# A change to a kernel

A Trainium2 kernel in Tile for eight cores. Each change is traced through the code before it is run; then its result is given, and at the end why.

## The inputs

From the reference program:

~~~python
kernel_name = 'mk_sandwich_d1_jaxref_r4_190b6e'
_drawn_inputs = setup_float32
def setup_float32(seed: int=0):
    np.random.seed(seed)
    _w = jnp.asarray
    def _L0_attn_setup():
        import jax, jax.numpy as jnp
        import numpy as np
        H = 16
        def rotate_half(x):
            x1 = x[..., ::2]
            x2 = x[..., 1::2]
            return jnp.concatenate((-x2, x1), axis=-1)
        def rope_cache(n, hd):
            freqs = 10000.0 ** (-jnp.arange(0, hd, 2, dtype=jnp.float32) / hd)
            angles = jnp.arange(n, dtype=jnp.float32)[:, None] * freqs
            sin = jnp.sin(angles)
            cos = jnp.cos(angles)
            sin = jnp.stack([sin, sin], axis=-1).reshape(n, hd)
            cos = jnp.stack([cos, cos], axis=-1).reshape(n, hd)
            return (sin, cos)
        key = jax.random.key(0)
        k1, k2, k3 = jax.random.split(key, 3)
        dim, inner = (256, 256)
        x = jax.random.normal(k1, (2, 512, dim), dtype=jnp.float32)
        w_qkv = jax.random.normal(k2, (dim, 3 * inner), dtype=jnp.float32) * dim ** (-0.5)
        w_out = jax.random.normal(k3, (inner, dim), dtype=jnp.float32) * inner ** (-0.5)
        b_out = jnp.zeros((dim,), dtype=jnp.float32)
        return {'x': x, 'w_qkv': w_qkv, 'w_out': w_out, 'b_out': b_out}
    _L0_attn_in = _L0_attn_setup()
    def _L0_ffn_setup():
        import jax, jax.numpy as jnp
        import numpy as np
        TOP_K = 2
        key = jax.random.key(0)
        ks = jax.random.split(key, 7)
        B, L, D, H, E, S = (2, 512, 256, 128, 16, 512)
        s = lambda fan_in: (1.0 / np.sqrt(fan_in)).astype(np.float32)
        return {'x': jax.random.normal(ks[0], (B, L, D), jnp.float32), 'gate_w': jax.random.normal(ks[1], (E, D), jnp.float32) * s(D), 'w1': jax.random.normal(ks[2], (E, H, D), jnp.float32) * s(D), 'w2': jax.random.normal(ks[3], (E, D, H), jnp.float32) * s(H), 'sfc1': jax.random.normal(ks[4], (S, D), jnp.float32) * s(D), 'sfc2': jax.random.normal(ks[5], (S, D), jnp.float32) * s(D), 'sfc3': jax.random.normal(ks[6], (D, S), jnp.float32) * s(S)}
    _L0_ffn_in = _L0_ffn_setup()
    _d = {'L0_attn_x': _L0_attn_in['x'], 'L0_attn_w_qkv': _L0_attn_in['w_qkv'], 'L0_attn_w_out': _L0_attn_in['w_out'], 'L0_attn_b_out': _L0_attn_in['b_out'], 'L0_ffn_gate_w': _L0_ffn_in['gate_w'], 'L0_ffn_w1': _L0_ffn_in['w1'], 'L0_ffn_w2': _L0_ffn_in['w2'], 'L0_ffn_sfc1': _L0_ffn_in['sfc1'], 'L0_ffn_sfc2': _L0_ffn_in['sfc2'], 'L0_ffn_sfc3': _L0_ffn_in['sfc3']}
    _x0 = _d['L0_attn_x']
    _d['L0_attn_x'] = jax.random.normal(jax.random.fold_in(jax.random.key(0), 1), (8, 512, 256), dtype=_x0.dtype)
    del _x0
    return _d
def setup_float32(seed=0):
    import zlib
    import numpy as np
    out = dict(_drawn_inputs(seed))
    spreads = {'L0_attn_b_out': (0.0, 0.1)}
    factors = {}
    for name, (base, spread) in spreads.items():
        noise = np.random.default_rng([zlib.crc32(name.encode()), seed]).standard_normal(out[name].shape)
        drawn = base * np.exp(spread * noise) if base else spread * noise
        out[name] = jnp.asarray(drawn.astype(out[name].dtype))
    for name, factor in factors.items():
        out[name] = (out[name] * factor).astype(out[name].dtype)
    return out
def setup_inputs():
    return {k: jnp.asarray(v).astype(jnp.bfloat16) for k, v in setup_float32(0).items()}
~~~

## The kernel

This version passes the check below.

~~~python
import numpy as np
import ml_dtypes
import concourse.bass as bass
import concourse.tile as tile
from concourse import mybir
from concourse.kernels.custom_comms.mesh import tile_mesh_allgather_device
BF = mybir.dt.bfloat16
F32 = mybir.dt.float32
I32 = mybir.dt.int32
ALU = mybir.AluOpType
ACT = mybir.ActivationFunctionType
AX = mybir.AxisListType
GROUPS = [list(range(8))]
N, D, H, HD, E = 512, 256, 16, 16, 16
EPS = 1e-5
SCALE = float(HD**-0.5)
SAFE = 60.0
def input_shard_spec():
    c8 = ("core_a", "core_b", "hbm")
    return {
        "L0_attn_x": (c8, None, None),
        "L0_ffn_w1": (c8, None, None),
        "L0_ffn_w2": (c8, None, None),
        "L0_ffn_sfc1": (("core_a", "core_b"), "hbm"),
        "L0_ffn_sfc2": (("core_a", "core_b"), "hbm"),
        "L0_ffn_sfc3": ("hbm", ("core_a", "core_b")),
    }
def _tables():
    freqs = 10000.0 ** (-np.arange(0, HD, 2, dtype=np.float32) / HD)
    pos = np.arange(N).reshape(128, 4).T.reshape(-1)
    ang = pos.astype(np.float32)[:, None] * freqs
    sin = np.repeat(np.sin(ang), 2, axis=1)
    cos = np.repeat(np.cos(ang), 2, axis=1)
    src = np.zeros(HD, dtype=int)
    sgn = np.zeros(HD, dtype=np.float32)
    for d in range(HD):
        if d < HD // 2:
            src[d], sgn[d] = 2 * d + 1, -1.0
        else:
            src[d], sgn[d] = 2 * (d - HD // 2), 1.0
    tcos = np.zeros((128, N), np.float32)
    tsin = np.zeros((128, N), np.float32)
    s1 = np.zeros((2, 128, 128), np.float32)
    s2 = np.zeros((2, 128, 128), np.float32)
    for g in range(8):
        for d in range(HD):
            tcos[g * 16 + d] = cos[:, d]
            tsin[g * 16 + src[d]] = sgn[d] * sin[:, d]
            s1[g // 4, g * 16 + d, (g % 4) * 32 + d] = 1.0
            s2[g // 4, g * 16 + src[d], (g % 4) * 32 + d] = 1.0
    ident = np.eye(128, dtype=np.float32)
    e0 = np.zeros((128, 128), np.float32)
    e0[0] = 1.0
    blk = np.zeros((128, 4, 16), np.float32)
    msk = np.zeros((128, 8), np.float32)
    for g in range(4):
        msk[32 * g : 32 * g + 16, g] = 1.0
        msk[32 * g + 16, 4 + g] = 1.0
        for j in range(4):
            blk[32 * g : 32 * g + 16, j, 4 * j + g] = 1.0
    big = np.concatenate(
        [ident, tcos, tsin, s1[0], s1[1], s2[0], s2[1], e0, blk.reshape(128, 64)], axis=1
    )
    return np.ascontiguousarray(big).astype(ml_dtypes.bfloat16), np.concatenate([msk, ident], axis=1)
def kernel(tc, ins, outs):
    nc = tc.nc
    x, wqkv, wout, bout = (ins["L0_attn_" + k] for k in ("x", "w_qkv", "w_out", "b_out"))
    gw, w1, w2, sf1, sf2, sf3 = (ins["L0_ffn_" + k] for k in ("gate_w", "w1", "w2", "sfc1", "sfc2", "sfc3"))
    out = outs[0]
    big, fmk = _tables()
    cdram = nc.inline_tensor(big, name="ctab")
    fdram = nc.inline_tensor(fmk, name="ftab")
    with (
        tc.sbuf_pool(name="cst", bufs=1) as cst,
        tc.sbuf_pool(name="wk", bufs=1) as wk,
        tc.psum_pool(name="ps", bufs=1) as ps,
        tc.tile_pool(name="dr", bufs=1, space=bass.MemoryType.DRAM) as dr,
    ):
        X = cst.tile([128, 4, D], BF, name="X")
        nc.sync.dma_start(out=X[:], in_=x[0].rearrange("(p t) d -> p t d", p=128))
        CT = cst.tile([128, big.shape[1]], BF, name="CT")
        nc.scalar.dma_start(out=CT[:, 0:128], in_=cdram[:, 0:128])
        WQ = cst.tile([128, 2, 768], BF, name="WQ")
        nc.scalar.dma_start(out=WQ[:], in_=wqkv.rearrange("(k p) m -> p k m", p=128))
        nc.sync.dma_start(out=CT[:, 128:], in_=cdram[:, 128:])
        FM = cst.tile([128, 136], F32, name="FM")
        nc.sync.dma_start(out=FM[:], in_=fdram[:, :])
        W1N = cst.tile([128, 2, D], BF, name="W1N")
        nc.sync.dma_start(out=W1N[:], in_=w1.rearrange("e h d -> h e d"))
        W2N = cst.tile([128, 4, 128], BF, name="W2N")
        nc.sync.dma_start(out=W2N[:], in_=w2.rearrange("e (k p) h -> p (e k) h", p=128))
        SN = cst.tile([128, 3, 128], BF, name="SN")
        for i, sf in enumerate((sf1, sf2, sf3)):
            nc.sync.dma_start(out=SN[:, i, :], in_=sf[:, :])
        GWN = cst.tile([16, D], BF, name="GWN")
        nc.sync.dma_start(out=GWN[:], in_=gw[:, :])
        WO = cst.tile([128, 2, D], BF, name="WO")
        nc.sync.dma_start(out=WO[:], in_=wout.rearrange("(k p) m -> p k m", p=128))
        BP = cst.tile([128, D], BF, name="BP")
        nc.gpsimd.memset(BP[:], 0.0)
        nc.sync.dma_start(out=BP[0:1, :], in_=bout.rearrange("(o d) -> o d", o=1))
        ident = CT[:, 0:128]
        COS = CT[:, 128:640]
        SIN = CT[:, 640:1152]
        S1 = [CT[:, 1152:1280], CT[:, 1280:1408]]
        S2 = [CT[:, 1408:1536], CT[:, 1536:1664]]
        E0 = CT[:, 1664:1792]
        BLK = [CT[:, 1792 + 16 * j : 1808 + 16 * j] for j in range(4)]
        identF = FM[:, 8:136]
        VA = cst.tile([128, 4, H, HD + 1], BF, name="VA")
        nc.gpsimd.memset(VA[:], 1.0)
        eps_t = cst.tile([128, 1], F32, name="eps_t")
        nc.vector.memset(eps_t[:], EPS)
        mhalf = cst.tile([128, 2], F32, name="mhalf")
        nc.gpsimd.memset(mhalf[:], -0.5)
        def m_psum(shape, dt, name):
            return ps.tile(shape, dt, name=name, tag="m", bufs=2)
        zw = cst.tile([128, N], BF, name="zw")
        nc.vector.memset(zw[:], 0.0)
        pz0 = ps.tile([128, N], F32, name="pz0", tag="acc", bufs=2)
        for i in range(11):
            nc.tensor.matmul(pz0[:], zw[:, 0:128], zw[:], start=True, stop=True)
        XN = cst.tile([128, 4, D], BF, name="XN")
        mv1 = cst.tile([128, 4, 2], F32, name="mv1")
        st1 = cst.tile([128, 4, 6], F32, name="st1")
        for t in range(4):
            nc.vector.bn_stats(st1[:, t, :], X[:, t, :])
            nc.vector.bn_aggr(mv1[:, t, :], st1[:, t, :])
        rs1 = cst.tile([128, 4], F32, name="rs1")
        sd1 = cst.tile([128, 4], F32, name="sd1")
        nc.scalar.activation(sd1[:], mv1[:, :, 1], ACT.Sqrt, bias=eps_t[:])
        warm = cst.tile([128, 1], F32, name="warm")
        nc.scalar.activation(warm[:], sd1[:, 0:1], ACT.Exp)
        nc.vector.reciprocal(rs1[:], sd1[:])
        for t in range(4):
            e = nc.gpsimd if t == 3 else nc.vector
            e.tensor_scalar(XN[:, t, :], X[:, t, :], mv1[:, t, 0:1], rs1[:, t : t + 1], ALU.subtract, ALU.mult)
        XT = cst.tile([128, 2, N], BF, name="XT")
        for k in range(2):
            pt = m_psum([128, N], BF, "pt")
            for t in range(4):
                nc.tensor.transpose(pt[:, t * 128 : (t + 1) * 128], XN[:, t, k * 128 : (k + 1) * 128], ident)
            if k == 0:
                nc.vector.tensor_copy(XT[:, k, :], pt[:])
            else:
                nc.scalar.copy(XT[:, k, :], pt[:])
        QP = [cst.tile([128, N], BF, name=f"QP{j}") for j in range(4)]
        KP = [cst.tile([128, N], BF, name=f"KP{j}") for j in range(4)]
        KZ = [cst.tile([128, N], BF, name=f"KZ{h}") for h in range(16)]
        def qk_dense(j, qk, via=None):
            pd = ps.tile([128, N], F32, name="pd", tag="acc", bufs=2) if j == 0 else m_psum([128, N], F32, "pd")
            for k in range(2):
                c = qk * 256 + j * 128
                nc.tensor.matmul(pd[:], WQ[:, k, c : c + 128], XT[:, k, :], start=k == 0, stop=k == 1)
            A = wk.tile([128, N], BF, name="A", tag="A", bufs=4)
            B = wk.tile([128, N], BF, name="B", tag="B", bufs=4)
            return pd, A, B
        def qk_rope(AB, lo, hi):
            pd, A, B = AB
            nc.vector.tensor_mul(A[:, lo:hi], pd[:, lo:hi], COS[:, lo:hi])
            nc.vector.tensor_mul(B[:, lo:hi], pd[:, lo:hi], SIN[:, lo:hi])
        def qk_pad(AB, u, lo=0, hi=N, tag="m"):
            _, A, B = AB
            pp = ps.tile([128, hi - lo], F32, name="pp", tag=tag, bufs=2)
            nc.tensor.matmul(pp[:], S1[u], A[:, lo:hi], start=True, stop=False)
            nc.tensor.matmul(pp[:], S2[u], B[:, lo:hi], start=False, stop=True)
            return pp
        def kz(j, gs, eng):
            for g in gs:
                eng.tensor_scalar(KZ[4 * j + g][:], KP[j][:], FM[:, g : g + 1], FM[:, 4 + g : 5 + g], ALU.mult, ALU.add)
        def v_tiles():
            for tp in range(2):
                pv_ = ps.tile([128, 2, D], F32, name="pvv", tag="s", bufs=2)
                for ti in range(2):
                    t = tp * 2 + ti
                    for k in range(2):
                        nc.tensor.matmul(pv_[:, ti, :], XT[:, k, t * 128 : (t + 1) * 128], WQ[:, k, 512:768], start=k == 0, stop=k == 1)
                nc.scalar.copy(VA[:, tp * 2 : tp * 2 + 2, :, 0:HD], pv_[:].rearrange("p t (h d) -> p t h d", h=H))
        def scores(hf, h):
            q0 = hf * 256
            s = ps.tile([128, 4, 256], F32, name="s", tag="s", bufs=2)
            for kt in range(4):
                nc.tensor.matmul(s[:, kt, :], KZ[h][:, kt * 128 : (kt + 1) * 128], QP[h // 4][:, q0 : q0 + 256], start=True, stop=True)
            p = wk.tile([128, 4, 256], BF, name="p", tag="p", bufs=6)
            nc.scalar.activation(p[:], s[:], ACT.Exp, scale=SCALE)
            return p
        def pv(acc, h, p):
            for qt in range(2):
                for kt in range(4):
                    nc.tensor.matmul(acc[qt][:, h * 17 : (h + 1) * 17], p[:, kt, qt * 128 : (qt + 1) * 128], VA[:, kt, h, :], start=kt == 0, stop=kt == 3)
        def attention(hf, acc, hs):
            hs = list(hs)
            P = {}
            for i, h in enumerate(hs):
                P[h] = scores(hf, h)
                if i >= 2:
                    pv(acc, hs[i - 2], P.pop(hs[i - 2]))
            for h in hs[-2:]:
                pv(acc, h, P.pop(h))
        def new_acc(nm):
            return [ps.tile([128, 512], F32, name=f"{nm}{i}", tag="acc", bufs=2) for i in range(2)]
        kAB = qk_dense(0, 1)
        qk_rope(kAB, 0, N)
        qAB = qk_dense(0, 0)
        qk_rope(qAB, 0, 256)
        pk = qk_pad(kAB, 0)
        pq = qk_pad(qAB, 0, 0, 256)
        nc.scalar.activation(KZ[0][:], pk[:], ACT.Identity, bias=FM[:, 4:5], scale=FM[:, 0:1])
        nc.vector.tensor_copy(QP[0][:, 0:256], pq[:])
        nc.scalar.copy(KP[0][:], pk[:])
        v_tiles()
        kz(0, range(1, 4), nc.vector)
        acc0 = new_acc("acc")
        def evac(T, AB, u, lo=0, hi=N):
            pp = qk_pad(AB, u, lo, hi)
            nc.vector.tensor_copy(T[:, lo:hi], pp[:])
        evac(KP[1], kAB, 1)
        evac(QP[1], qAB, 1, 0, 256)
        kz(1, range(4), nc.vector)
        kAB1 = qk_dense(1, 1)
        qk_rope(kAB1, 0, N)
        evac(KP[2], kAB1, 0)
        qAB1 = qk_dense(1, 0)
        qk_rope(qAB1, 0, 256)
        evac(QP[2], qAB1, 0, 0, 256)
        kz(2, range(4), nc.vector)
        evac(KP[3], kAB1, 1)
        evac(QP[3], qAB1, 1, 0, 256)
        kz(3, range(4), nc.gpsimd)
        attention(0, acc0, range(16))
        qk_rope(qAB, 256, N)
        qk_rope(qAB1, 256, N)
        for j in range(4):
            evac(QP[j], qAB if j < 2 else qAB1, j % 2, 256, N)
        mx = cst.tile([16, 2], F32, name="mx")
        for qk, tiles in ((1, KP), (0, QP)):
            pn = m_psum([16, N], F32, "pn")
            for j in range(4):
                sq = wk.tile([128, N], BF, name="sq", tag="sq", bufs=2)
                nc.vector.tensor_mul(sq[:], tiles[j][:], tiles[j][:])
                nc.tensor.matmul(pn[:], BLK[j], sq[:], start=j == 0, stop=j == 3)
            nc.vector.reduce_max(mx[:, qk : qk + 1], pn[:], axis=AX.X)
        ok = cst.tile([16, 1], BF, name="ok")
        nc.vector.tensor_mul(mx[:, 0:1], mx[:, 0:1], mx[:, 1:2])
        nc.vector.tensor_scalar(ok[:], mx[:, 0:1], (SAFE / SCALE) ** 2, None, ALU.is_lt)
        pf = m_psum([1, 1], F32, "pf")
        nc.tensor.matmul(pf[:], ok[:], VA[0:16, 0, 0, 16:17], start=True, stop=True)
        flag = cst.tile([1, 1], I32, name="flag")
        nc.vector.tensor_copy(flag[:], pf[:])
        fl = nc.values_load(flag[0:1, 0:1], min_val=0, max_val=16)
        with tc.If(fl < 16, preferred_fallthrough_block=False):
            for qt in range(2):
                NM = wk.tile([128, 4, 4, 32], BF, name="NM")
                nc.vector.memset(NM[:], 0.0)
                for h in range(16):
                    sm = m_psum([128, N], F32, "sm")
                    nc.tensor.matmul(sm[:], QP[h // 4][:, qt * 128 : (qt + 1) * 128], KZ[h][:], start=True, stop=True)
                    nc.vector.reduce_max(NM[:, h // 4, h % 4, 16:17], sm[:], axis=AX.X)
                for j in range(4):
                    pm = m_psum([128, 128], BF, "pm")
                    nc.tensor.transpose(pm[:], NM[:, j, :, :].rearrange("p g c -> p (g c)"), ident)
                    nc.vector.tensor_sub(QP[j][:, qt * 128 : (qt + 1) * 128], QP[j][:, qt * 128 : (qt + 1) * 128], pm[:])
        WM = cst.tile([128, 1408], BF, name="WM")
        WA = cst.tile([128, 8, 1408], BF, name="WA")
        pw = m_psum([128, 1024], BF, "pw")
        for e in range(2):
            for k in range(2):
                c = (e * 2 + k) * 128
                nc.tensor.transpose(pw[:, c : c + 128], W1N[:, e, k * 128 : (k + 1) * 128], ident)
        for i in range(4):
            nc.tensor.transpose(pw[:, 512 + i * 128 : 640 + i * 128], W2N[:, i, :], ident)
        nc.vector.tensor_copy(WM[:, 0:1024], pw[:])
        pw2 = m_psum([128, 416], BF, "pw2")
        for i in range(3):
            nc.tensor.transpose(pw2[:, i * 128 : (i + 1) * 128], SN[:, i, :], ident)
        for k in range(2):
            nc.tensor.transpose(pw2[:, 384 + k * 16 : 400 + k * 16], GWN[:, k * 128 : (k + 1) * 128], ident[0:16, 0:16])
        nc.vector.tensor_copy(WM[:, 1024:1408], pw2[:, 0:384])
        GT = cst.tile([128, 2, E], F32, name="GT")
        nc.vector.tensor_copy(GT[:].rearrange("p k e -> p (k e)"), pw2[:, 384:416])
        tile_mesh_allgather_device(tc, WA[:], WM[:], "R p f -> S p R f", replica_groups=GROUPS)
        X1 = cst.tile([128, 4, D], F32, name="X1")
        OG = [cst.tile([128, 8, 2 * D], BF, name=f"OG{h}") for h in range(2)]
        DD = [dr.tile([16, 256], BF, name=f"DD{h}") for h in range(2)]
        def stats(src, pfx):
            mv = wk.tile([128, 2, 2], F32, name=pfx + "mv", bufs=2)
            st = wk.tile([128, 2, 6], F32, name=pfx + "st", bufs=2)
            ve = wk.tile([128, 2], F32, name=pfx + "ve", bufs=2)
            rs = wk.tile([128, 2], F32, name=pfx + "rs", bufs=2)
            for i in range(2):
                nc.vector.bn_stats(st[:, i, :], src[i])
            for i in range(2):
                nc.vector.bn_aggr(mv[:, i, :], st[:, i, :])
            nc.gpsimd.tensor_scalar(ve[:], mv[:, :, 1], EPS, None, ALU.add)
            nc.gpsimd.tensor_tensor(rs[:], ve[:], mhalf[:], ALU.pow)
            return mv, rs
        def post(hf, acc):
            AT = wk.tile([128, 2, 256], BF, name="AT", bufs=2)
            pa = m_psum([128, 2, 256], BF, "pa")
            for qt in range(2):
                ov = acc[qt][:, 0 : 17 * H].rearrange("p (h d) -> p h d", h=H)
                rc = wk.tile([128, H], F32, name="rc", bufs=2)
                nc.vector.reciprocal(rc[:], ov[:, :, 16])
                an = wk.tile([128, H, HD], BF, name="an", bufs=2)
                nc.vector.tensor_mul(an[:], ov[:, :, 0:16], rc[:].unsqueeze(2).to_broadcast([128, H, HD]))
                anf = an[:].rearrange("p h d -> p (h d)")
                for k in range(2):
                    nc.tensor.transpose(pa[:, k, qt * 128 : (qt + 1) * 128], anf[:, k * 128 : (k + 1) * 128], ident)
            nc.vector.tensor_copy(AT[:], pa[:])
            po = m_psum([128, 2, D], F32, "po")
            for qt in range(2):
                for k in range(2):
                    nc.tensor.matmul(po[:, qt, :], AT[:, k, qt * 128 : (qt + 1) * 128], WO[:, k, :], start=k == 0, stop=False)
                nc.tensor.matmul(po[:, qt, :], E0, BP[:], start=False, stop=True)
            mv, rs = stats([po[:, 0, :], po[:, 1, :]], "a")
            for qt in range(2):
                t = hf * 2 + qt
                ln = wk.tile([128, D], F32, name="ln", bufs=2)
                nc.vector.tensor_scalar(ln[:], po[:, qt, :], mv[:, qt, 0:1], rs[:, qt : qt + 1], ALU.subtract, ALU.mult)
                nc.vector.tensor_add(X1[:, t, :], ln[:], X[:, t, :])
            mv, rs = stats([X1[:, hf * 2 + i, :] for i in range(2)], "b")
            X2F = wk.tile([128, 2, D], F32, name="X2F", bufs=2)
            for qt in range(2):
                nc.vector.tensor_scalar(X2F[:, qt, :], X1[:, hf * 2 + qt, :], mv[:, qt, 0:1], rs[:, qt : qt + 1], ALU.subtract, ALU.mult)
            X2T = wk.tile([128, 2, 256], BF, name="X2T", bufs=2)
            X2R = wk.tile([128, 2, 256], F32, name="X2R", bufs=2)
            px = m_psum([128, 2, 256], F32, "px")
            for qt in range(2):
                for k in range(2):
                    nc.tensor.transpose(px[:, k, qt * 128 : (qt + 1) * 128], X2F[:, qt, k * 128 : (k + 1) * 128], identF)
            nc.vector.tensor_copy(X2R[:], px[:])
            if hf == 0:
                nc.vector.tensor_copy(X2T[:], px[:])
            else:
                nc.scalar.copy(X2T[:], px[:])
            pl = m_psum([128, 2, E], F32, "pl")
            for qt in range(2):
                for k in range(2):
                    nc.tensor.matmul(pl[:, qt, :], X2R[:, k, qt * 128 : (qt + 1) * 128], GT[:, k, :], start=k == 0, stop=k == 1)
            L = wk.tile([128, 2, E], F32, name="L", bufs=2)
            nc.vector.tensor_copy(L[:], pl[:])
            m8 = wk.tile([128, 2, 8], F32, name="m8", bufs=2)
            rep = wk.tile([128, 2, E], F32, name="rep", bufs=2)
            th = wk.tile([128, 2, E], F32, name="th", bufs=2)
            DS = wk.tile([128, 2, E], BF, name="DS", bufs=2)
            nm = wk.tile([128, 2], F32, name="nm", bufs=2)
            for qt in range(2):
                nc.vector.max(m8[:, qt, :], L[:, qt, :])
            nc.vector.tensor_add(nm[:], m8[:, :, 0], m8[:, :, 1])
            nc.vector.tensor_scalar(nm[:], nm[:], -0.5, None, ALU.mult)
            for qt in range(2):
                nc.vector.memset(m8[:, qt, 2:8], 3.0e38)
                nc.vector.match_replace(rep[:, qt, :], m8[:, qt, :], L[:, qt, :], -3.0e38)
                nc.scalar.activation(th[:, qt, :], L[:, qt, :], ACT.Tanh, bias=nm[:, qt : qt + 1])
            nc.vector.tensor_tensor(rep[:], rep[:], L[:], ALU.not_equal)
            nc.vector.scalar_tensor_tensor(DS[:], th[:], 1.0, rep[:], ALU.add, ALU.mult)
            pt = m_psum([16, 256], BF, "pds")
            for qt in range(2):
                nc.tensor.transpose(pt[:, qt * 128 : (qt + 1) * 128], DS[:, qt, :], ident)
            DT = wk.tile([16, 256], BF, name="DT", bufs=2)
            nc.vector.tensor_scalar(DT[:], pt[:], 0.5, None, ALU.mult)
            nc.sync.dma_start(out=DD[hf][:], in_=DT[:])
            DB = wk.tile([128, 16, 256], BF, name="DB", bufs=2)
            nc.sync.dma_start(out=DB[:], in_=DD[hf][:].partition_broadcast(128))
            return X2T, DB
        def ffn(hf, X2T, DB):
            Y = new_acc("Y")
            zt = []
            def up(cols):
                z = ps.tile([128, 4, 256], F32, name="z", tag="s", bufs=2)
                for i, lw in enumerate(cols):
                    for k in range(2):
                        nc.tensor.matmul(z[:, i, :], lw(k), X2T[:, k, :], start=k == 0, stop=k == 1)
                return z
            def down(hd, rhs, first, last):
                for i in range(4):
                    for qt in range(2):
                        nc.tensor.matmul(Y[qt][:, 0:256], hd[:, i, qt * 128 : (qt + 1) * 128], rhs(i), start=first and i == 0, stop=last and i == 3)
            def sh_w(j):
                return [lambda k, i=i: WA[:, 2 * i + k, 1024 + j * 128 : 1152 + j * 128] for i in range(4)]
            z1 = up(sh_w(0))
            hs = wk.tile([128, 4, 256], BF, name="hs", bufs=3)
            nc.scalar.activation(hs[:], z1[:], ACT.Silu)
            z2 = up(sh_w(1))
            hd = wk.tile([128, 4, 256], BF, name="hd", bufs=3)
            nc.vector.tensor_mul(hd[:], hs[:], z2[:])
            pend = (hd, lambda i: WA[:, 2 * i : 2 * i + 2, 1280:1408], True, False)
            for g in range(4):
                es = [4 * g + i for i in range(4)]
                z = up([lambda k, e=e: WA[:, e // 2, (e % 2) * 256 + k * 128 : (e % 2) * 256 + k * 128 + 128] for e in es])
                down(*pend)
                hs = wk.tile([128, 4, 256], BF, name="hs", bufs=3)
                nc.scalar.activation(hs[:], z[:], ACT.Silu)
                hd = wk.tile([128, 4, 256], BF, name="hd", bufs=3)
                nc.vector.tensor_mul(hd[:], hs[:], DB[:, 4 * g : 4 * g + 4, :])
                pend = (hd, lambda i, es=es: WA[:, es[i] // 2, 512 + (es[i] % 2) * 256 : 768 + (es[i] % 2) * 256], False, g == 3)
            down(*pend)
            return Y
        def final(hf, Y):
            mv, rs = stats([Y[i][:, 0:256] for i in range(2)], "c")
            OM = wk.tile([128, 2, D], BF, name="OM", bufs=2)
            for qt in range(2):
                t = hf * 2 + qt
                ln = wk.tile([128, D], F32, name="ln", bufs=2)
                nc.vector.tensor_scalar(ln[:], Y[qt][:, 0:256], mv[:, qt, 0:1], rs[:, qt : qt + 1], ALU.subtract, ALU.mult)
                nc.vector.tensor_add(OM[:, qt, :], ln[:], X1[:, t, :])
            tile_mesh_allgather_device(tc, OG[hf][:], OM[:].rearrange("p t d -> p (t d)"), "R p f -> S p R f", replica_groups=GROUPS)
            nc.sync.dma_start(
                out=out.rearrange("r (p t) d -> p r (t d)", p=128)[:, :, hf * 512 : hf * 512 + 512],
                in_=OG[hf][:],
            )
        acc1 = new_acc("acc")
        r0 = post(0, acc0)
        attention(1, acc1, range(16))
        r1 = post(1, acc1)
        Y0 = ffn(0, *r0)
        final(0, Y0)
        Y1 = ffn(1, *r1)
        final(1, Y1)
~~~

## The check

Each version is built for the chip and then run in the instruction-level simulator with its race detector on. The run must end, and the outputs must be finite and agree with the reference within bounds. A version can fail by a data race, a semaphore race, a deadlock, NaN or inf, wrong values, a read of memory that it has not written, or a refusal by the build. The simulator fills memory that was never written with NaN and refuses most reads of bytes that still belong to an earlier tile. Tile gives a tile its slot at its first write; tiles of one tag take their slots in the order in which the code first writes them, while other ready work may be reordered; a deadlock over slots is found when the kernel is built.

## Change 1, to the kernel above

~~~diff
--- before.py
+++ after.py
@@ -15,6 +15,7 @@
 EPS = 1e-5
 SCALE = float(HD**-0.5)
 SAFE = 60.0
+SPLIT = 12
 def input_shard_spec():
     c8 = ("core_a", "core_b", "hbm")
     return {
@@ -40,27 +41,22 @@
             src[d], sgn[d] = 2 * (d - HD // 2), 1.0
     tcos = np.zeros((128, N), np.float32)
     tsin = np.zeros((128, N), np.float32)
-    s1 = np.zeros((2, 128, 128), np.float32)
-    s2 = np.zeros((2, 128, 128), np.float32)
+    rot = np.zeros((128, 128), np.float32)
     for g in range(8):
         for d in range(HD):
             tcos[g * 16 + d] = cos[:, d]
             tsin[g * 16 + src[d]] = sgn[d] * sin[:, d]
-            s1[g // 4, g * 16 + d, (g % 4) * 32 + d] = 1.0
-            s2[g // 4, g * 16 + src[d], (g % 4) * 32 + d] = 1.0
+            rot[g * 16 + src[d], g * 16 + d] = 1.0
     ident = np.eye(128, dtype=np.float32)
     e0 = np.zeros((128, 128), np.float32)
     e0[0] = 1.0
-    blk = np.zeros((128, 4, 16), np.float32)
+    blk = np.zeros((128, 2, 16), np.float32)
     msk = np.zeros((128, 8), np.float32)
-    for g in range(4):
-        msk[32 * g : 32 * g + 16, g] = 1.0
-        msk[32 * g + 16, 4 + g] = 1.0
-        for j in range(4):
-            blk[32 * g : 32 * g + 16, j, 4 * j + g] = 1.0
-    big = np.concatenate(
-        [ident, tcos, tsin, s1[0], s1[1], s2[0], s2[1], e0, blk.reshape(128, 64)], axis=1
-    )
+    for g in range(8):
+        msk[16 * g : 16 * g + 16, g] = 1.0
+        for j in range(2):
+            blk[16 * g : 16 * g + 16, j, 8 * j + g] = 1.0
+    big = np.concatenate([ident, tcos, tsin, rot, e0, blk.reshape(128, 32)], axis=1)
     return np.ascontiguousarray(big).astype(ml_dtypes.bfloat16), np.concatenate([msk, ident], axis=1)
 def kernel(tc, ins, outs):
     nc = tc.nc
@@ -102,13 +98,14 @@
         ident = CT[:, 0:128]
         COS = CT[:, 128:640]
         SIN = CT[:, 640:1152]
-        S1 = [CT[:, 1152:1280], CT[:, 1280:1408]]
-        S2 = [CT[:, 1408:1536], CT[:, 1536:1664]]
-        E0 = CT[:, 1664:1792]
-        BLK = [CT[:, 1792 + 16 * j : 1808 + 16 * j] for j in range(4)]
+        ROT = CT[:, 1152:1280]
+        E0 = CT[:, 1280:1408]
+        BLK = [CT[:, 1408 + 16 * j : 1424 + 16 * j] for j in range(2)]
         identF = FM[:, 8:136]
         VA = cst.tile([128, 4, H, HD + 1], BF, name="VA")
         nc.gpsimd.memset(VA[:], 1.0)
+        AN = cst.tile([128, 4, D], BF, name="AN")
+        nc.gpsimd.memset(AN[:], 0.0)
         eps_t = cst.tile([128, 1], F32, name="eps_t")
         nc.vector.memset(eps_t[:], EPS)
         mhalf = cst.tile([128, 2], F32, name="mhalf")
@@ -144,10 +141,11 @@
                 nc.vector.tensor_copy(XT[:, k, :], pt[:])
             else:
                 nc.scalar.copy(XT[:, k, :], pt[:])
-        QP = [cst.tile([128, N], BF, name=f"QP{j}") for j in range(4)]
-        KP = [cst.tile([128, N], BF, name=f"KP{j}") for j in range(4)]
-        KZ = [cst.tile([128, N], BF, name=f"KZ{h}") for h in range(16)]
-        def qk_dense(j, qk, via=None):
+        QD = [cst.tile([128, N], BF, name=f"QD{j}") for j in range(2)]
+        KD = [cst.tile([128, N], BF, name=f"KD{j}") for j in range(2)]
+        KZA = cst.tile([128, 16, N], BF, name="KZA")
+        SQ = [[cst.tile([128, N], BF, name=f"SQ{qk}{j}") for j in range(2)] for qk in range(2)]
+        def qk_dense(j, qk):
             pd = ps.tile([128, N], F32, name="pd", tag="acc", bufs=2) if j == 0 else m_psum([128, N], F32, "pd")
             for k in range(2):
                 c = qk * 256 + j * 128
@@ -155,19 +153,19 @@
             A = wk.tile([128, N], BF, name="A", tag="A", bufs=4)
             B = wk.tile([128, N], BF, name="B", tag="B", bufs=4)
             return pd, A, B
-        def qk_rope(AB, lo, hi):
+        def qk_rope(AB, lo=0, hi=N):
             pd, A, B = AB
             nc.vector.tensor_mul(A[:, lo:hi], pd[:, lo:hi], COS[:, lo:hi])
             nc.vector.tensor_mul(B[:, lo:hi], pd[:, lo:hi], SIN[:, lo:hi])
-        def qk_pad(AB, u, lo=0, hi=N, tag="m"):
+        def qk_rot(AB, lo=0, hi=N):
             _, A, B = AB
-            pp = ps.tile([128, hi - lo], F32, name="pp", tag=tag, bufs=2)
-            nc.tensor.matmul(pp[:], S1[u], A[:, lo:hi], start=True, stop=False)
-            nc.tensor.matmul(pp[:], S2[u], B[:, lo:hi], start=False, stop=True)
+            pp = m_psum([128, hi - lo], F32, "pp")
+            nc.tensor.matmul(pp[:], ident, A[:, lo:hi], start=True, stop=False)
+            nc.tensor.matmul(pp[:], ROT, B[:, lo:hi], start=False, stop=True)
             return pp
-        def kz(j, gs, eng):
-            for g in gs:
-                eng.tensor_scalar(KZ[4 * j + g][:], KP[j][:], FM[:, g : g + 1], FM[:, 4 + g : 5 + g], ALU.mult, ALU.add)
+        def kz(hs, eng):
+            for h in hs:
+                eng.tensor_scalar(KZA[:, h, :], KD[h // 8][:], FM[:, h % 8 : h % 8 + 1], None, ALU.mult)
         def v_tiles():
             for tp in range(2):
                 pv_ = ps.tile([128, 2, D], F32, name="pvv", tag="s", bufs=2)
@@ -176,90 +174,101 @@
                     for k in range(2):
                         nc.tensor.matmul(pv_[:, ti, :], XT[:, k, t * 128 : (t + 1) * 128], WQ[:, k, 512:768], start=k == 0, stop=k == 1)
                 nc.scalar.copy(VA[:, tp * 2 : tp * 2 + 2, :, 0:HD], pv_[:].rearrange("p t (h d) -> p t h d", h=H))
+        P = {}
         def scores(hf, h):
             q0 = hf * 256
             s = ps.tile([128, 4, 256], F32, name="s", tag="s", bufs=2)
             for kt in range(4):
-                nc.tensor.matmul(s[:, kt, :], KZ[h][:, kt * 128 : (kt + 1) * 128], QP[h // 4][:, q0 : q0 + 256], start=True, stop=True)
+                nc.tensor.matmul(s[:, kt, :], KZA[:, h, kt * 128 : (kt + 1) * 128], QD[h // 8][:, q0 : q0 + 256], start=True, stop=True)
             p = wk.tile([128, 4, 256], BF, name="p", tag="p", bufs=6)
             nc.scalar.activation(p[:], s[:], ACT.Exp, scale=SCALE)
-            return p
-        def pv(acc, h, p):
+            P[(hf, h)] = p
+        def pv(acc, hf, h):
+            p = P.pop((hf, h))
             for qt in range(2):
                 for kt in range(4):
                     nc.tensor.matmul(acc[qt][:, h * 17 : (h + 1) * 17], p[:, kt, qt * 128 : (qt + 1) * 128], VA[:, kt, h, :], start=kt == 0, stop=kt == 3)
-        def attention(hf, acc, hs):
-            hs = list(hs)
-            P = {}
-            for i, h in enumerate(hs):
-                P[h] = scores(hf, h)
-                if i >= 2:
-                    pv(acc, hs[i - 2], P.pop(hs[i - 2]))
-            for h in hs[-2:]:
-                pv(acc, h, P.pop(h))
         def new_acc(nm):
             return [ps.tile([128, 512], F32, name=f"{nm}{i}", tag="acc", bufs=2) for i in range(2)]
         kAB = qk_dense(0, 1)
-        qk_rope(kAB, 0, N)
+        qk_rope(kAB)
         qAB = qk_dense(0, 0)
         qk_rope(qAB, 0, 256)
-        pk = qk_pad(kAB, 0)
-        pq = qk_pad(qAB, 0, 0, 256)
-        nc.scalar.activation(KZ[0][:], pk[:], ACT.Identity, bias=FM[:, 4:5], scale=FM[:, 0:1])
-        nc.vector.tensor_copy(QP[0][:, 0:256], pq[:])
-        nc.scalar.copy(KP[0][:], pk[:])
+        pk = qk_rot(kAB)
+        pq = qk_rot(qAB, 0, 256)
+        nc.scalar.activation(KZA[:, 0, :], pk[:], ACT.Copy, scale=FM[:, 0:1])
+        nc.vector.tensor_copy(QD[0][:, 0:256], pq[:])
+        nc.scalar.copy(KD[0][:], pk[:])
+        nc.scalar.activation(SQ[1][0][:], kAB[0][:], ACT.Square)
         v_tiles()
-        kz(0, range(1, 4), nc.vector)
+        nc.scalar.activation(SQ[0][0][:], qAB[0][:], ACT.Square)
+        kz(range(1, 4), nc.vector)
+        qk_rope(qAB, 256, N)
         acc0 = new_acc("acc")
-        def evac(T, AB, u, lo=0, hi=N):
-            pp = qk_pad(AB, u, lo, hi)
-            nc.vector.tensor_copy(T[:, lo:hi], pp[:])
-        evac(KP[1], kAB, 1)
-        evac(QP[1], qAB, 1, 0, 256)
-        kz(1, range(4), nc.vector)
+        kz(range(4, 8), nc.vector)
         kAB1 = qk_dense(1, 1)
-        qk_rope(kAB1, 0, N)
-        evac(KP[2], kAB1, 0)
+        qk_rope(kAB1)
         qAB1 = qk_dense(1, 0)
         qk_rope(qAB1, 0, 256)
-        evac(QP[2], qAB1, 0, 0, 256)
-        kz(2, range(4), nc.vector)
-        evac(KP[3], kAB1, 1)
-        evac(QP[3], qAB1, 1, 0, 256)
-        kz(3, range(4), nc.gpsimd)
-        attention(0, acc0, range(16))
-        qk_rope(qAB, 256, N)
+        nc.vector.tensor_mul(SQ[1][1][:], kAB1[0][:], kAB1[0][:])
         qk_rope(qAB1, 256, N)
-        for j in range(4):
-            evac(QP[j], qAB if j < 2 else qAB1, j % 2, 256, N)
+        nc.vector.tensor_mul(SQ[0][1][:], qAB1[0][:], qAB1[0][:])
+        pk = qk_rot(kAB1)
+        nc.vector.tensor_copy(KD[1][:], pk[:])
+        pq = qk_rot(qAB1)
+        nc.vector.tensor_copy(QD[1][:], pq[:])
+        kz(range(8, 12), nc.vector)
+        kz(range(12, 16), nc.gpsimd)
+        for h in range(8):
+            scores(0, h)
+            if h >= 2:
+                pv(acc0, 0, h - 2)
+        pq = qk_rot(qAB, 256, N)
+        nc.vector.tensor_copy(QD[0][:, 256:N], pq[:])
         mx = cst.tile([16, 2], F32, name="mx")
-        for qk, tiles in ((1, KP), (0, QP)):
+        for qk in (1, 0):
             pn = m_psum([16, N], F32, "pn")
-            for j in range(4):
-                sq = wk.tile([128, N], BF, name="sq", tag="sq", bufs=2)
-                nc.vector.tensor_mul(sq[:], tiles[j][:], tiles[j][:])
-                nc.tensor.matmul(pn[:], BLK[j], sq[:], start=j == 0, stop=j == 3)
+            for j in range(2):
+                nc.tensor.matmul(pn[:], BLK[j], SQ[qk][j][:], start=j == 0, stop=j == 1)
             nc.vector.reduce_max(mx[:, qk : qk + 1], pn[:], axis=AX.X)
         ok = cst.tile([16, 1], BF, name="ok")
         nc.vector.tensor_mul(mx[:, 0:1], mx[:, 0:1], mx[:, 1:2])
-        nc.vector.tensor_scalar(ok[:], mx[:, 0:1], (SAFE / SCALE) ** 2, None, ALU.is_lt)
-        pf = m_psum([1, 1], F32, "pf")
-        nc.tensor.matmul(pf[:], ok[:], VA[0:16, 0, 0, 16:17], start=True, stop=True)
-        flag = cst.tile([1, 1], I32, name="flag")
-        nc.vector.tensor_copy(flag[:], pf[:])
-        fl = nc.values_load(flag[0:1, 0:1], min_val=0, max_val=16)
-        with tc.If(fl < 16, preferred_fallthrough_block=False):
-            for qt in range(2):
-                NM = wk.tile([128, 4, 4, 32], BF, name="NM")
-                nc.vector.memset(NM[:], 0.0)
-                for h in range(16):
-                    sm = m_psum([128, N], F32, "sm")
-                    nc.tensor.matmul(sm[:], QP[h // 4][:, qt * 128 : (qt + 1) * 128], KZ[h][:], start=True, stop=True)
-                    nc.vector.reduce_max(NM[:, h // 4, h % 4, 16:17], sm[:], axis=AX.X)
-                for j in range(4):
-                    pm = m_psum([128, 128], BF, "pm")
-                    nc.tensor.transpose(pm[:], NM[:, j, :, :].rearrange("p g c -> p (g c)"), ident)
-                    nc.vector.tensor_sub(QP[j][:, qt * 128 : (qt + 1) * 128], QP[j][:, qt * 128 : (qt + 1) * 128], pm[:])
+        nc.vector.tensor_scalar(ok[:], mx[:, 0:1], (0.5 * SAFE / SCALE) ** 2, None, ALU.is_lt)
+        pf = m_psum([128, 1], F32, "pf")
+        nc.tensor.matmul(pf[:], ok[:].to_broadcast([16, 128]), VA[0:16, 0, 0, 16:17], start=True, stop=True)
+        flag = cst.tile([128, 1], I32, name="flag")
+        nc.vector.tensor_scalar(flag[:], pf[:], 16.0, None, ALU.is_lt)
+        for h in range(8, SPLIT):
+            scores(0, h)
+            pv(acc0, 0, h - 2)
+        fl = nc.values_load(flag[0:1, 0:1], min_val=0, max_val=1)
+        with tc.If(fl != 0, preferred_fallthrough_block=False):
+            for j in range(2):
+                with tc.For_i(0, 8) as g:
+                    kh = KZA[:, bass.ds(g + 8 * j, 1), :].rearrange("p o n -> p (o n)")
+                    for qt in range(4):
+                        sm = m_psum([128, N], F32, "sm")
+                        nc.tensor.matmul(sm[:], QD[j][:, qt * 128 : (qt + 1) * 128], kh, start=True, stop=True)
+                        nm = wk.tile([128, 1], F32, name="nmx", bufs=2)
+                        nc.vector.reduce_max(nm[:], sm[:], axis=AX.X)
+                        nc.vector.tensor_scalar(nm[:], nm[:], -SCALE, None, ALU.mult)
+                        pe = wk.tile([128, N], BF, name="pe", bufs=2)
+                        nc.scalar.activation(pe[:], sm[:], ACT.Exp, bias=nm[:], scale=SCALE)
+                        pt = m_psum([128, 4, 128], BF, "ptx")
+                        for kt in range(4):
+                            nc.tensor.transpose(pt[:, kt, :], pe[:, kt * 128 : (kt + 1) * 128], ident)
+                        px = wk.tile([128, 4, 128], BF, name="pxx", bufs=2)
+                        nc.vector.tensor_copy(px[:], pt[:])
+                        po = m_psum([128, 17], F32, "pox")
+                        for kt in range(4):
+                            va = VA[:, kt, bass.ds(g + 8 * j, 1), :].rearrange("p o d -> p (o d)")
+                            nc.tensor.matmul(po[:], px[:, kt, :], va, start=kt == 0, stop=kt == 3)
+                        rx = wk.tile([128, 1], F32, name="rx", bufs=2)
+                        nc.vector.reciprocal(rx[:], po[:, 16:17])
+                        nc.vector.tensor_scalar(AN[:, qt, bass.ds(g * 16 + 128 * j, 16)], po[:, 0:16], rx[:], None, ALU.mult)
+        for h in range(SPLIT, 16):
+            scores(0, h)
+            pv(acc0, 0, h - 2)
         WM = cst.tile([128, 1408], BF, name="WM")
         WA = cst.tile([128, 8, 1408], BF, name="WA")
         pw = m_psum([128, 1024], BF, "pw")
@@ -304,6 +313,7 @@
                 an = wk.tile([128, H, HD], BF, name="an", bufs=2)
                 nc.vector.tensor_mul(an[:], ov[:, :, 0:16], rc[:].unsqueeze(2).to_broadcast([128, H, HD]))
                 anf = an[:].rearrange("p h d -> p (h d)")
+                nc.vector.copy_predicated(anf, flag[:].to_broadcast([128, D]), AN[:, hf * 2 + qt, :])
                 for k in range(2):
                     nc.tensor.transpose(pa[:, k, qt * 128 : (qt + 1) * 128], anf[:, k * 128 : (k + 1) * 128], ident)
             nc.vector.tensor_copy(AT[:], pa[:])
@@ -409,9 +419,16 @@
                 out=out.rearrange("r (p t) d -> p r (t d)", p=128)[:, :, hf * 512 : hf * 512 + 512],
                 in_=OG[hf][:],
             )
+        for h in range(2):
+            scores(1, h)
+            pv(acc0, 0, 14 + h)
+        r0 = post(0, acc0)
         acc1 = new_acc("acc")
-        r0 = post(0, acc0)
-        attention(1, acc1, range(16))
+        for h in range(2, 16):
+            scores(1, h)
+            pv(acc1, 1, h - 2)
+        for h in range(14, 16):
+            pv(acc1, 1, h)
         r1 = post(1, acc1)
         Y0 = ffn(0, *r0)
         final(0, Y0)
~~~

### Trace

1. Diff, hunk by hunk.
 - `SPLIT = 12` is a loop bound.
 - `_tables`: s1, s2 become one `rot`; blk becomes [128,2,16]; msk uses 16-row groups.
 - CT slices: ROT, E0, BLK at new columns. AN [128,4,256] BF is new, with a GpSimd memset.
 - QP/KP (four each) become QD/KD (two each). KZ becomes KZA [128,16,512]. SQ (four tiles) is new.
 - `qk_rot`, `kz`, `scores`, `pv`: new operands; `P` is keyed by (hf, h).
 - Prologue: Copy with a pointer scale, Square out of PSUM, new order on tags "acc" and "m".
 - Norm check: BLK against SQ, pf [128,1], flag [128,1] inverted.
 - The If now holds two For_i loops that write AN.
 - `post` gains `copy_predicated`. The tail runs heads 14 and 15 of half 0 beside half 1, and `new_acc("acc")` follows `post(0)`.

2. Do the table columns line up? The widths are 128 + 512 + 512 + 128 + 128 + 32 = 1440. ROT is 1152:1280, E0 1280:1408, BLK[0] 1408:1424, BLK[1] 1424:1440. The DMAs fill 0:128 and 128: of a tile sized by `big.shape[1]`. FM is still 8 + 128 = 136 columns. Every slice lands on its table.

3. Is the rotation right without padding? `matmul(pp, ident, A, start=True, stop=False)` gives pd·cos at row 16g+d. `matmul(pp, ROT, B, ...)` gives row 16g+d the value of B at row 16g+src[d], which is pd[src]·sgn[d]·sin. Hand rows: d=0 takes src 1 with sign -1; d=7 takes src 15; d=8 takes src 0 with +1; d=15 takes src 14. src is a permutation of 0..15, so no tsin row is overwritten. That is the old formula, in dense head order.

4. Does each score keep only its head? KZA[:,h,:] is KD[h//8] times FM[:, h%8], which is 1 on rows 16(h%8) to 16(h%8)+15 and 0 elsewhere. Head 0: rows 0–15 of tile 0. Head 11: rows 48–63 of tile 1. Head 15: rows 112–127. The contraction with all 128 rows of QD[h//8] keeps one head. The old ones row only carried the maximum, which QD no longer holds, so nothing depends on it.

5. Are all KZA heads written before reading? Head 0 comes from ScalarE Copy, 1–3, 4–7 and 8–11 from VectorE, 12–15 from GpSimd. KD[0] and KD[1] are copied before their readers in code order. QD[0] gets 0:256 early and 256:512 after `scores(0, 7)`, before the If and `scores(1, 0)`; QD[1] is copied whole. GpSimd reads only SBUF here (KD, FM), so its PSUM ban is respected.

6. Could "acc" block? First writes run pz0, k pd, q pd, acc0[0], acc0[1]. The q pd takes pz0's slot, whose last access is a matmul. acc0[0] takes k pd's slot after rope and Square; acc0[1] takes q pd's after rope 0:256, Square and rope 256:512, all written before the first `pv`. No reader of a pd needs acc0, so there is no cycle.

7. Could "m" block? After the two pt tiles come pk, pq, kAB1 pd, qAB1 pd, pk, pq, pq, pn, pn, pf. The second pk wants kAB1's slot: its rope and `SQ[1][1]` product precede it and write SBUF. The next pq wants qAB1's slot: both rope halves and `SQ[0][1]` precede. A and B have four buffers for four pairs, so qAB's A and B survive until `qk_rot(qAB, 256, N)`. ScalarE Square and VectorE rope both read one pd bank; the Trainium skill's PSUM page counts such reads as a collision if simultaneous, but these are accesses of one tile that Tile serializes by bank.

8. Does the score pipeline match its pops? Heads 0–7 pop 0–5; 8–11 pop 6–9; 12–15 pop 10–13. Then `scores(1,0)` pops (0,14), `scores(1,1)` pops (0,15). After `post(0)`, h=2 pops (1,0), h=15 pops (1,13), and the last loop pops 14 and 15. Three p tiles are live at most, of six. Every 17-column block of acc0 is written before `post(0, acc0)`. acc1 is first written after post 0's readers in order, and Y0 after post 1's.

9. Is the guard's value right? SQ is taken before rope; rope preserves each pair's norm. `BLK[j]` maps rows 16g.. to row 8j+g, so pn has 16 head rows. The limit is (0.5·60/0.25)² = 14400. q and k entries are about unit variance, so squared norms sit near 16 with maxima in the tens; products are a few thousand. ok is 1 in all 16 rows. The stationary operand is ok broadcast to [16,128], the moving one VA's ones column, so each pf row is 16. `is_lt 16.0` gives flag 0, and the If is skipped.

10. Would the loop be sound if taken? Head g+8j is the right slice of KZA and VA; AN columns 16g+128j match `anf`. Four qt trips use sm, ptx, pox over two slots: pox takes sm's slot after max and exp, the next sm takes ptx's after its copy. The contraction of px over 128 keys per kt is consistent. Dynamic slices move only free offsets, never partitions.

11. Does `copy_predicated` corrupt or read unwritten bytes? AN is memset whole; flag covers 128 partitions. With flag 0, `anf` keeps the division result; the transposes read it afterwards. Both SBUF inputs start at partition 0, so the quadrant hazard on the Trainium skill's VectorE page does not arise. Mask int32 against bf16 data: the Trainium skill does not say whether that mix is limited.

12. Other operands. `ACT.Copy` takes a pointer scale: an ACTIVATE accepts scale as a per-partition pointer, and no bias is given. `fl != 0` and `For_i(0, 8)` rest on builder behaviour not printed; nothing in the lines contradicts them.

13. Space. PSUM stays 2 (m) + 4 (s) + 2 (acc) = 8 banks; ptx is 1 KiB, pox 68 bytes. SBUF growth is a few KiB net at most, since QP, KP, sq, NM and table columns shrink.

14. Weighing: no ordering or value fault appeared. The riskiest new access is `copy_predicated` reading AN and flag, closed by the whole-tile memset and by flag being computed as 0 on all 128 partitions. Residual doubt lies in build acceptance of the new forms. The forecast is a pass.

Verdict before the run: it passes the check (chance of passing: 77 in 100).

### Result

The version was refused by the build.

~~~text
AssertionError: tensor_tensor: in0 and in1 cannot both be in PSUM; an instruction reads at most one non-scalar input from PSUM (copy one to SBUF first)
~~~

## Trying a fix

The build refuses a `tensor_tensor` whose in0 and in1 both lie in PSUM. `qk_dense(1, 1)` and `qk_dense(1, 0)` return their projections `pd` from `m_psum`, so `kAB1[0]` and `qAB1[0]` are PSUM tiles. The change added `nc.vector.tensor_mul(SQ[1][1][:], kAB1[0][:], kAB1[0][:])` and the same line for `SQ[0][1]` with `qAB1`; each passes one PSUM tile as both inputs. The first is likely the one that raised the message, being earlier in the code, and the second breaks the same rule. The old norm check multiplied SBUF tiles. A repair must square with one PSUM input. `ACT.Square` does so, exactly as the change already does for `SQ[1][0]` and `SQ[0][0]`, and needs no staging tile. The other printed VectorE products with a PSUM operand pair it with an SBUF one.

~~~diff
--- before.py
+++ after.py
@@ -211,7 +211,7 @@
         qAB1 = qk_dense(1, 0)
         qk_rope(qAB1, 0, 256)
-        nc.vector.tensor_mul(SQ[1][1][:], kAB1[0][:], kAB1[0][:])
+        nc.scalar.activation(SQ[1][1][:], kAB1[0][:], ACT.Square)
         qk_rope(qAB1, 256, N)
-        nc.vector.tensor_mul(SQ[0][1][:], qAB1[0][:], qAB1[0][:])
+        nc.scalar.activation(SQ[0][1][:], qAB1[0][:], ACT.Square)
         pk = qk_rot(kAB1)
         nc.vector.tensor_copy(KD[1][:], pk[:])
~~~

Each square now has one PSUM input and writes the same SBUF tile. The two ScalarE reads stand before the `qk_rot` calls that reuse the "m" slots and depend on nothing later, so no slot cycle appears, and the space is unchanged. The remaining risk is a second refusal that this one hid: the int32 mask of `copy_predicated` on bf16 data, the broadcast stationary operand, or the dynamic slices in the loops. Chance of passing: 72 in 100.

The patched version passed the check.

The pass confirms that the build accepts both `ACT.Square` reads of PSUM, and the new forms that the forecast feared; the check builds and simulates, so the pass is no run on a chip. The patch cures the fault and keeps the change, giving up only VectorE as the engine of the two squares. The try's "must square with one PSUM input" is too narrow: the rule is at most one, so a square of an SBUF copy would also comply.

## Why change 1 failed

The PSUM page of the Trainium skill gives the rule that decides the case: a VectorE instruction takes at most one tensor input from PSUM. Naming one tile twice is still two inputs. Before the change, `nc.vector.tensor_mul(sq[:], tiles[j][:], tiles[j][:])` squared the tiles of `KP` and `QP`, which had been copied to SBUF.

On a chip. The build refuses this version, so no program exists and nothing reaches a chip.

The trace in hindsight. Step 7 met the faulty products and used them only for slot order: "its rope and `SQ[1][1]` product precede it and write SBUF". It recorded where the output goes and did not ask where the two inputs lie. Step 12, "Other operands", skipped these lines, and step 14 then forecast a pass, which the build's refusal shows to be wrong. Reading `return pd, A, B` beside `m_psum([128, N], F32, "pd")` would have shown it.

Step 9 is also false where it says "rope preserves each pair's norm". `_tables` gives d = 0 the source 1 and d = 1 the source 3, so the combined elements are not closed pairs. Since cos² + sin² is 1 in each row and src is a permutation, the norm can grow by at most √2 each for q and k, a factor of 2 in the product. That bound fits `0.5 * SAFE`; the guard is conservative, not exact. The step's 14400 is right.

To carry over. When a change moves an elementwise VectorE operation from an SBUF copy to the matmul's PSUM tile, look up the memory of every tensor input; a square written as `tensor_mul` of one PSUM tile with itself counts as two PSUM inputs.
